# A change to a kernel

A Trainium2 kernel in Tile. Each change is traced through the code before it is run; then its result is given, and at the end why.

## The reference

~~~python
import numpy as np
import jax
import jax.numpy as jnp
def _softmax(x, axis=-1):
    return jax.nn.softmax(x, axis=axis)
def _gelu(x):
    return jax.nn.gelu(x, approximate=True)
def _silu(x):
    return jax.nn.silu(x)
def _sigmoid(x):
    return jax.nn.sigmoid(x)
def _layernorm(x, axis=-1, eps=1e-5):
    m = jnp.mean(x, axis=axis, keepdims=True)
    v = jnp.var(x, axis=axis, keepdims=True)
    return (x - m) / jnp.sqrt(v + eps)
def _scatter_add(tgt, idx, src, axis=0):
    return tgt.at[idx].add(src)
def _segment_sum(src, seg, n):
    return jax.ops.segment_sum(src, seg, n)
kernel_name = 'mk_adj_seq_d1_adj_256_870abe'
def setup_inputs(seed: int = 0):
    np.random.seed(seed)
    _w = jnp.asarray
    def _rec_inputs():
        import jax
        import jax.numpy as jnp
        _gk = jax.random.key(seed)
        x = -9.806e-05 + 1 * jax.random.normal(jax.random.fold_in(_gk, 1), (16, 1024, 256), jnp.float32)
        _a = jax.random.bernoulli(jax.random.fold_in(_gk, 2), 0.00390625, (1024, 1024))
        _a = jnp.logical_or(_a, jnp.swapaxes(_a, -1, -2))
        _a = jnp.logical_or(_a, jnp.eye(1024, dtype=bool))
        _af = _a.astype(jnp.float32)
        _af = _af * jax.random.uniform(jax.random.fold_in(_gk, 3), (1024, 1024), jnp.float32, 0.05, 0.189921)
        adj = _af
        return x, adj
    x, adj = _rec_inputs()
    def _L0_gnn_setup():
        import jax, jax.numpy as jnp
        import numpy as np
        B, C, D = (16, 128, 256)
        key = jax.random.key(seed)
        ks = jax.random.split(key, 12)
        s = 0.05
        return {'h_t': jax.random.normal(ks[0], (B, C, D), jnp.float32), 'A_a': jax.random.normal(ks[1], (C, C), jnp.float32) * s, 'A_m': jax.random.normal(ks[2], (C, C), jnp.float32) * s, 'W1': jax.random.normal(ks[3], (2 * D, D), jnp.float32) * s, 'b1': jax.random.normal(ks[4], (D,), jnp.float32) * s, 'W2': jax.random.normal(ks[5], (D, 1), jnp.float32) * s, 'b2': jax.random.normal(ks[6], (1,), jnp.float32) * s, 'Wa': jax.random.normal(ks[7], (D, D), jnp.float32) * s, 'ba': jax.random.normal(ks[8], (D,), jnp.float32) * s, 'Wm': jax.random.normal(ks[9], (D, D), jnp.float32) * s, 'bm': jax.random.normal(ks[10], (D,), jnp.float32) * s, 'beta1': jnp.float32(1.0), 'beta2': jnp.float32(1.0), 'beta3': jnp.float32(1.0)}
    _L0_gnn_all = _L0_gnn_setup()
    _L0_gnn_in = {k: v for k, v in _L0_gnn_all.items() if k in ('W1', 'b1', 'W2', 'b2', 'Wa', 'ba', 'Wm', 'bm', 'beta1', 'beta2', 'beta3', )}
    del _L0_gnn_all
    return {
        "x": x,
        "adj": adj,
        "L0_gnn_W1": _L0_gnn_in["W1"],
        "L0_gnn_b1": _L0_gnn_in["b1"],
        "L0_gnn_W2": _L0_gnn_in["W2"],
        "L0_gnn_b2": _L0_gnn_in["b2"],
        "L0_gnn_Wa": _L0_gnn_in["Wa"],
        "L0_gnn_ba": _L0_gnn_in["ba"],
        "L0_gnn_Wm": _L0_gnn_in["Wm"],
        "L0_gnn_bm": _L0_gnn_in["bm"],
        "L0_gnn_beta1": _L0_gnn_in["beta1"],
        "L0_gnn_beta2": _L0_gnn_in["beta2"],
        "L0_gnn_beta3": _L0_gnn_in["beta3"],
    }
def reference(x, adj, L0_gnn_W1, L0_gnn_b1, L0_gnn_W2, L0_gnn_b2, L0_gnn_Wa, L0_gnn_ba, L0_gnn_Wm, L0_gnn_bm, L0_gnn_beta1, L0_gnn_beta2, L0_gnn_beta3):
    import jax
    import jax.numpy as jnp
    def _L0_gnn_ref(h_t, A_a, A_m, W1, b1, W2, b2, Wa, ba, Wm, bm, beta1, beta2, beta3):
        import jax, jax.numpy as jnp
        import numpy as np
        B, C, D = (16, 128, 256)
        d = h_t.shape[-1]
        pre_u = jnp.einsum('bud,dk->buk', h_t, W1[:d])
        pre_v = jnp.einsum('bvd,dk->bvk', h_t, W1[d:])
        hidden = jax.nn.relu(pre_u[:, :, None, :] + pre_v[:, None, :, :] + b1)
        S = jax.nn.sigmoid(jnp.einsum('buvk,ko->buvo', hidden, W2)[..., 0] + b2[0])
        a_t = jnp.einsum('buv,bud->bvd', S * A_a, h_t)
        m_t = jnp.einsum('uv,bud->bvd', A_m, h_t) * h_t
        z_t = beta1 * h_t + beta2 * (jnp.einsum('bvd,de->bve', a_t, Wa) + ba) + beta3 * (jnp.einsum('bvd,de->bve', m_t, Wm) + bm)
        return z_t
    x = _L0_gnn_ref(x, adj, adj, L0_gnn_W1, L0_gnn_b1, L0_gnn_W2, L0_gnn_b2, L0_gnn_Wa, L0_gnn_ba, L0_gnn_Wm, L0_gnn_bm, L0_gnn_beta1, L0_gnn_beta2, L0_gnn_beta3)
    return x
~~~

## The kernel

This version passes the check below.

~~~python
from contextlib import ExitStack
import concourse.bass as bass
import concourse.tile as tile
from concourse import bass_isa, mybir
from concourse._compat import with_exitstack
FP = mybir.dt.float32
FR = mybir.dt.float32r
I32 = mybir.dt.int32
AF = mybir.ActivationFunctionType
ALU = mybir.AluOpType
AX = mybir.AxisListType
P = 128
@with_exitstack
def kernel_body(
    ctx: ExitStack,
    tc: tile.TileContext,
    x: bass.AP,
    xT: bass.AP,
    adj: bass.AP,
    adjT: bass.AP,
    W1: bass.AP,
    b1: bass.AP,
    W2: bass.AP,
    b2: bass.AP,
    Wa: bass.AP,
    ba: bass.AP,
    Wm: bass.AP,
    bm: bass.AP,
    beta1: bass.AP,
    beta2: bass.AP,
    beta3: bass.AP,
    out: bass.AP,
):
    nc = tc.nc
    B, N, D = x.shape
    NT = N // P
    DC = D // P
    GB = 4
    NG = B // GB
    GD = GB * D
    W = 64
    NW = P // W
    TW = 5
    E = TW * P
    S = 24
    U = W // 2
    V = 16
    FROM = [0, 11, 24, 37, 48]
    NEW = [0] + [v + V for v in FROM[:-1]]
    RC = 4 + S
    BIG = float(N * N)
    assert D == 256 and DC == 2 and NW == 2 and S % 8 == 0 and FROM[-1] + V == W and len(FROM) == TW
    const = ctx.enter_context(tc.tile_pool(name="const", bufs=1))
    dram = ctx.enter_context(tc.tile_pool(name="dram", bufs=1, space=bass.MemoryType.DRAM))
    table = [dram.tile([N, 2 * GD], FP, name=f"table{g}") for g in range(NG)]
    adj_flat = adjT.rearrange("v (u one) -> (v u) one", one=1)
    x_rows = x.rearrange("b n d -> n b d")
    xT_rows = xT.rearrange("b (c p) n -> p (b c) n", p=P)
    def load_rows(src, n, name, engine=nc.scalar, at_=None):
        t = const.tile([P, n], FP, name=name) if at_ is None else at_
        engine.dma_start(t, bass.AP(tensor=src.tensor, offset=src.offset, ap=[[0, P], [1, n]]))
        return t
    def load_weights(src, name, engine=nc.scalar):
        t = const.tile([P, DC, D], FP, name=name)
        engine.dma_start(t, src.rearrange("(c p) k -> p c k", p=P))
        return t
    w_u = load_weights(W1[0:D], "w_u")
    def fixed(shape, name, dt=FP):
        return const.tile(shape, dt, name=name)
    ones = fixed([P, 2], "ones")
    nc.vector.memset(ones[:, 0:1], 1.0)
    nc.vector.memset(ones[:, 1:2], -1.0)
    nc.scalar.activation(fixed([P, 2], "gated"), ones, AF.Sigmoid)
    ukey = fixed([P, N], "ukey")
    nc.vector.tensor_tensor_scan(ukey, ones[:, 0:1].to_broadcast([P, N]), ones[:, 1:2].to_broadcast([P, N]),
                                 float(N + 1), ALU.mult, ALU.add)
    upto = fixed([P, E], "upto")
    nc.vector.tensor_scalar(upto, ukey[:, :E], -1.0, float(N), ALU.mult, ALU.add)
    rows32 = fixed([P, 32], "rows32")
    nc.vector.transpose(rows32, upto[:, :32])
    row = rows32[:, 0:1]
    for q in range(1, P // 32):
        sl = slice(32 * q, 32 * q + 32)
        nc.vector.tensor_scalar(row[sl], row[sl], float(32 * q), None, ALU.add)
    sides = fixed([P, NW], "sides")
    nc.vector.tensor_scalar(sides[:, 0:1], row, float(W), None, ALU.is_lt)
    nc.vector.tensor_scalar(sides[:, 1:2], row, float(W), None, ALU.is_ge)
    late = sides[:, 1:2]
    inw = fixed([P, 1], "inw")
    nc.vector.scalar_tensor_tensor(inw, late, -float(W), row, ALU.mult, ALU.add)
    bounds = fixed([P, 2, TW], "bounds")
    for j in range(TW):
        nc.gpsimd.memset(bounds[:, 0, j:j + 1], float(NEW[j]))
        nc.gpsimd.memset(bounds[:, 1, j:j + 1], float(FROM[j]))
    reached = fixed([P, TW], "reached")
    nc.vector.tensor_scalar(reached, bounds[:, 0, :], inw, None, ALU.is_le)
    start_ = fixed([P, TW], "start_")
    nc.vector.tensor_scalar(start_, upto[:, :TW], float(P), BIG, ALU.mult, ALU.add)
    nc.vector.tensor_tensor(start_, start_, reached, ALU.mult)
    nc.vector.tensor_scalar(start_, start_, -BIG, None, ALU.add)
    until = fixed([P, 1], "until")
    nc.vector.tensor_scalar(bounds[:, 1, :], bounds[:, 1, :], inw, None, ALU.is_le, ALU.add, accum_out=until)
    nc.vector.tensor_scalar(until, until, float(P), None, ALU.mult)
    place = fixed([P, TW, V], "place")
    for j in range(TW):
        nc.gpsimd.tensor_copy(place[:, j, :], upto[:, FROM[j]:FROM[j] + V])
    ident = fixed([P, P], "ident")
    nc.vector.tensor_scalar(ident, upto[:, :P], row, None, ALU.is_equal)
    slot, nth = fixed([P, E], "slot"), upto[:, :S]
    known = fixed([P, 3], "known")
    nc.vector.tensor_scalar(known[:, 0:1], row, float(N), -BIG, ALU.mult, ALU.add)
    nc.gpsimd.tensor_copy(known[:, 1:2], inw)
    nc.gpsimd.memset(known[:, 2:3], float(N + 1))
    for j in range(TW):
        for half in range(2):
            nc.gpsimd.tensor_copy(
                slot[:, j * P + half * W:j * P + half * W + W].rearrange("p (e f g) -> p e f g", e=2, f=8),
                upto[:, j * P:(j + 1) * P].rearrange("p (e g half f) -> p half e f g", e=2, g=4, half=2)[:, half ^ j % 2])
    spot = fixed([P, 2], "spot")
    before = fixed([P, P], "before")
    for j in range(2):
        nc.vector.scalar_tensor_tensor(before, slot[:, j * P:(j + 1) * P], float(-j * P), ident, ALU.add, ALU.mult,
                                       accum_out=spot[:, j:j + 1])
    nc.vector.tensor_scalar(before, upto[:, :P], row, None, ALU.is_gt)
    nc.vector.tensor_scalar(before[:, W:], before[:, W:], late, None, ALU.mult)
    slot_of = fixed([P, NW, TW], "slot_of")
    for j in range(2):
        nc.vector.tensor_scalar(slot_of[:, 0, j::2], upto[:, j:TW:2], float(P), spot[:, j:j + 1], ALU.mult, ALU.add)
    nc.vector.tensor_copy(slot_of[:, 1, :], slot_of[:, 0, :])
    nc.gpsimd.tensor_scalar(slot, slot, 0.5, None, ALU.add)
    unit = fixed([P, P], "unit", FR)
    nc.vector.tensor_scalar(unit, upto[:, :P], 0.0, None, ALU.is_ge)
    edge = fixed([P, 1], "edge")
    nc.vector.tensor_scalar(edge, inw, 0.0, None, ALU.is_equal)
    def spread(parts, v):
        nc.vector.tensor_copy(parts, v)
        nc.vector.tensor_tensor(parts[W:], v[W:], parts[W:].bitcast(FP), ALU.subtract)
        nc.vector.tensor_scalar(parts, parts.bitcast(FP), edge, None, ALU.mult)
    b1_p = fixed([P, D], "b1_p", FR)
    bias_p = fixed([P, D], "bias_p", FR)
    uidx = const.tile([P, NT * NW, TW], I32, name="uidx")
    vidx = const.tile([P, NT * NW, TW], I32, name="vidx")
    val = const.tile([P, NT * NW, TW], FP, name="val")
    onehot = const.tile([P, NT * NW, TW, V], mybir.dt.bfloat16, name="onehot")
    whose = const.tile([P, NT * NW, E], mybir.dt.uint8, name="whose")
    thr = const.tile([P, NT], FP, name="thr")
    rest = const.tile([P, NT], FP, name="rest")
    taken = const.tile([P, NT], FP, name="taken")
    nc.gpsimd.memset(val, 0.0)
    turns = const.tile([P, NT + 1], I32, name="turns")
    main = ctx.enter_context(ExitStack())
    gat = main.enter_context(tc.tile_pool(name="gat", bufs=1))
    one = main.enter_context(tc.tile_pool(name="one", bufs=1))
    big = main.enter_context(tc.tile_pool(name="big", bufs=2))
    hts = main.enter_context(tc.tile_pool(name="hts", bufs=1))
    wk = main.enter_context(tc.tile_pool(name="wk", bufs=3))
    lst = ExitStack()
    lists_done = lst.close
    lst = lst.enter_context(tc.tile_pool(name="lst", bufs=1))
    psc = main.enter_context(tc.tile_pool(name="psc", bufs=2, space=bass.MemoryType.PSUM))
    psa = main.enter_context(tc.tile_pool(name="psa", bufs=1, space=bass.MemoryType.PSUM))
    psm = main.enter_context(tc.tile_pool(name="psm", bufs=3, space=bass.MemoryType.PSUM))
    def small(name):
        return psm.tile([P, 512], FP, name="misc")
    def aside(vt):
        return psc.tile([P, GD], FP, name="pc") if vt < EARLY - 1 else small("pl")
    NF = 8
    at_slot, free = {}, list(range(NF))
    EARLY = 4
    fetched = []
    for i in range(NF):
        fetched.append(gat.tile([P, 2 * GD], FP, name=f"fetched{i}"))
    for unset in (fetched[NF - 3][:, :GD], fetched[NF - 2], fetched[NF - 1][:, GD:]):
        nc.gpsimd.memset(unset, 0.0)
    Rs = [lst.tile([P, RC], FP, name=f"R{i}") for i in range(EARLY)]
    for R in Rs:
        nc.gpsimd.tensor_copy(R[:, 1:4], known)
    def lists(vt):
        key = fetched[vt + 1][:, :N] if vt < EARLY else lst.tile([P, N], FP, name="key", bufs=1)
        nc.sync.dma_start(key, adjT[vt * P:(vt + 1) * P, :])
        yield "load"
        R = Rs[vt % EARLY]
        top = R[:, 4:]
        unread = whose[:, vt * NW:(vt + 1) * NW, :].rearrange("p w e -> p (w e)")[:, :N]
        for c in range(0, N, N if vt < EARLY else N // 2):
            c = slice(c, c + (N if vt < EARLY else N // 2))
            nc.vector.scalar_tensor_tensor(key[:, c], key[:, c], 0.0, ukey[:, c], ALU.not_equal, ALU.mult)
            yield "op"
        yield "slot"
        nc.scalar.activation(unread, key, AF.Sign, accum_out=rest[:, vt:vt + 1])
        yield "cut"
        cand = lst.tile([P, N // P, 8], FP, name="cand", bufs=2)
        for c in range(N // P):
            nc.vector.max(cand[:, c, :], key[:, c * P:(c + 1) * P])
            if c < N // P - 1:
                yield "op"
        yield "cut"
        cut = lst.tile([P, 1], FP, name="cut", bufs=2)
        nc.vector.tensor_reduce(cut, cand[:, :, 7], AX.X, ALU.max)
        yield "op"
        keys = cand.rearrange("p c e -> p (c e)")
        nc.vector.scalar_tensor_tensor(keys, keys, cut, keys, ALU.is_ge, ALU.mult)
        yield "op"
        for s in range(0, S, 8):
            nc.vector.max(top[:, s:s + 8], keys)
            yield "op"
            if s + 8 < S:
                nc.vector.scalar_tensor_tensor(keys, keys, top[:, s + 7:s + 8], keys, ALU.is_lt, ALU.mult)
                yield "op"
        used = lst.tile([P, S + 1], FP, name="used", bufs=4)
        many = lst.tile([P, 1], FP, name="many", bufs=4)
        nc.vector.tensor_scalar(used[:, :S], top, 0.0, None, ALU.is_gt, ALU.add, accum_out=many)
        yield "op"
        ahead_ = lst.tile([P, TW], FP, name="ahead", bufs=4)
        nc.vector.tensor_scalar(ahead_, reached, many, None, ALU.mult)
        yield "step"
        pw = aside(vt)
        nc.tensor.matmul(pw[:, :TW], before, ahead_, start=True, stop=False)
        nc.tensor.matmul(pw[:, :TW], ident, start_, start=False, stop=True)
        yield "wait"
        first = R[:, 0:1]
        nc.vector.tensor_reduce(first, pw[:, :TW], AX.X, ALU.max)
        yield "op"
        held = taken[:, vt:vt + 1]
        nc.vector.tensor_scalar(held, first, -1.0, until, ALU.mult, ALU.add)
        yield "op"
        nc.vector.tensor_scalar(held, held, 0.0, many, ALU.max, ALU.min)
        yield "op"
        span = lst.tile([P, 2], FP, name="span", bufs=4)
        nc.vector.tensor_scalar(span[:, 0:1], held, 0.5, None, ALU.mult)
        yield "op"
        nc.vector.scalar_tensor_tensor(span[:, 1:2], held, -0.5, first, ALU.mult, ALU.subtract)
        yield "cut"
        nc.vector.scalar_tensor_tensor(used, upto[:, :S + 1], held, R[:, 3:], ALU.is_equal, ALU.mult,
                                       accum_out=thr[:, vt:vt + 1])
        yield "op"
        RR = lst.tile([P, NW, RC], FP, name="RR", bufs=2)
        nc.vector.tensor_tensor(RR, R.unsqueeze(1).to_broadcast([P, NW, RC]), sides.unsqueeze(2).to_broadcast([P, NW, RC]),
                                ALU.mult)
        mark = lst.tile([P, E], FP, name="made", bufs=1)
        few = lst.tile([P, E], mybir.dt.uint8, name="few", bufs=2)
        yield "slot"
        nc.scalar.activation(mark, slot, AF.Abs, bias=span[:, 1:2])
        nc.scalar.activation(mark, mark, AF.Sign, bias=span[:, 0:1], scale=-1.0)
        nc.scalar.activation(mark, mark, AF.Relu)
        yield "step"
        nc.scalar.copy(few, mark)
        for w in range(NW):
            for h in range(2):
                nc.sync.dma_start(whose[h * W:(h + 1) * W, vt * NW + w, :], few[w * W:(w + 1) * W])
        pe = aside(vt)
        for j in range(TW):
            nc.tensor.matmul(pe[:, j * NW * RC:(j + 1) * NW * RC], mark[:, j * P:(j + 1) * P],
                             RR.rearrange("p w r -> p (w r)"), start=True, stop=True)
        M = NW * TW
        L = lst.tile([P, M, RC], FP, name="L", bufs=2)
        nc.scalar.copy(L.rearrange("p (w j) r -> p w j r", w=NW),
                       pe[:, :M * RC].rearrange("p (j w r) -> p w j r", w=NW, r=RC))
        yield "wait"
        s_of = lst.tile([P, M], FP, name="s_of", bufs=2)
        nc.vector.tensor_tensor(s_of, slot_of.rearrange("p w j -> p (w j)"), L[:, :, 0], ALU.subtract)
        yield "op"
        eq = lst.tile([P, M, S], FP, name="eq", bufs=1)
        nc.vector.tensor_tensor(eq, nth.unsqueeze(1).to_broadcast([P, M, S]),
                                s_of.unsqueeze(2).to_broadcast([P, M, S]), ALU.is_equal)
        yield "op"
        nc.vector.tensor_tensor(eq, eq, L[:, :, 4:], ALU.mult)
        yield "op"
        k_of = lst.tile([P, M], FP, name="k_of", bufs=2)
        nc.vector.tensor_reduce(k_of, eq, AX.X, ALU.add)
        yield "op"
        sl = slice(vt * NW, (vt + 1) * NW)
        nc.vector.tensor_scalar(uidx[:, sl].rearrange("p w j -> p (w j)"), k_of, -1.0, float(N), ALU.mult, ALU.add)
        yield "op"
        nc.vector.tensor_tensor(k_of, L[:, :, 1], k_of, ALU.subtract)
        yield "op"
        nc.vector.tensor_scalar(vidx[:, sl].rearrange("p w j -> p (w j)"), k_of, BIG + N + vt * P * N, None, ALU.add)
        yield "op"
        wanted.extend((i, j) for i in range(vt * NW, (vt + 1) * NW) for j in range(TW))
        yield "cut"
        col = L.rearrange("p (w j) r -> p w j r", w=NW)
        nc.vector.tensor_tensor(
            onehot[:, sl], place.unsqueeze(1).to_broadcast([P, NW, TW, V]),
            col[:, :, :, 2:3].to_broadcast([P, NW, TW, V]), ALU.is_equal)
    wanted = []
    def fetch_val(n):
        for i, j in wanted[:n]:
            nc.gpsimd.indirect_dma_start(
                out=val[:, i, j:j + 1], out_offset=None, in_=adj_flat,
                in_offset=bass.IndirectOffsetOnAxis(ap=vidx[:, i, j:j + 1], axis=0),
                bounds_check=N * N - 1, oob_is_err=False)
        del wanted[:n]
    longest = const.tile([P, NT], FP, name="longest")
    def count_rest():
        most = const.tile([P, 1], FP, name="most")
        nc.vector.tensor_reduce(most, longest, AX.X, ALU.max)
        nc.vector.tensor_copy(turns[:, :NT], longest)
        nc.vector.tensor_copy(turns[:, NT:], most)
    due = {}
    def after(step, f):
        due.setdefault(step, []).append(f)
    FIRST = 6
    order = [(g, vt) for some in (range(FIRST), range(FIRST, NT)) for g in range(2) for vt in some]
    again = [(g, vt) for g in range(2) for vt in range(FIRST, NT)]
    order += [(g, vt) for g in range(2, NG) for vt in range(NT)]
    hTs = {}
    NH = NT + 2
    def hT_places(pool, n, first=0):
        return [pool.tile([P, GB, DC, P], FP, name=f"hT{first + i}") for i in range(n)]
    wide = hts.tile([P, GB, DC, N], FP, name="wide")
    hT_free = hT_places(hts, NH - NT)
    flat = list(hT_free)
    def drop_hT(k, step=None):
        t = hTs.pop(k)
        if step is None:
            hT_free.append(t)
        else:
            after(step, lambda: hT_free.append(t))
    def load_hT(k, engine=nc.sync):
        g, nt = k
        hTs[k] = hT_free.pop(0)
        engine.dma_start(hTs[k].rearrange("p b c n -> p (b c) n"),
                         xT_rows[:, g * GB * DC:(g + 1) * GB * DC, nt * P:(nt + 1) * P])
    def copy_h(k, engine=nc.scalar):
        g, nt = k
        engine.dma_start(table[g][nt * P:(nt + 1) * P, GD:].rearrange("n (b d) -> n b d", b=GB),
                            x_rows[nt * P:(nt + 1) * P, g * GB:(g + 1) * GB, :])
    def half_product(p, hT, wt, h, begun):
        for bb in range(2):
            for i in range(DC):
                nc.tensor.matmul(p[:, bb * D:(bb + 1) * D], hT[:, 2 * h + bb, i, :], wt[:, i, :],
                                 start=(i == 0 and not begun), stop=(i == DC - 1), skip_group_check=begun)
    def add_row(p, parts):
        nc.tensor.matmul(p, unit, parts.unsqueeze(1).to_broadcast([P, 2, D]),
                         start=True, stop=False, skip_group_check=True)
    behind = []
    def copied(step, t, p):
        if ROOM <= step < BS * T - 4 and step % T in BEHIND or step == BS * T - 7:
            behind.append((t, p))
        else:
            nc.scalar.copy(t, p)
    def rows(k, tab=None):
        g, nt = k
        for h in range(2):
            step = yield
            c = slice(2 * h * D, (2 * h + 2) * D)
            p = small("p")
            half_product(p, hTs[k], w_u, h, False)
            t = big.tile([P, 2 * D], FP, name=f"tab{h}") if tab is None else tab[:, c]
            copied(step, t, p)
            if h == 1 and k in again:
                drop_hT(k, step + 1 if tab is None else None)
            if tab is None:
                after(step + 1, lambda t=t, c=c: nc.sync.dma_start(table[g][nt * P:(nt + 1) * P, c], t))
        if tab is not None:
            after(step + 1, lambda: nc.sync.dma_start(table[g][nt * P:(nt + 1) * P, :GD], tab))
    cuts = {}
    def halves(k):
        X = cuts[k] = [big.tile([P, GD], FR, name="X", bufs=3)]
        if k >= APART:
            for h in range(2):
                step = yield
                c = slice(2 * h * D, (2 * h + 2) * D)
                p = small("p")
                add_row(p, b1_p)
                half_product(p, hTs[order[k]], w_v, h, True)
                nc.scalar.copy(X[0][:, c], p)
                step = yield
                nc.tensor.matmul(p, minus[0], X[0][:, c], start=False, stop=True, skip_group_check=True)
                if h == 0:
                    X.append(big.tile([P, GD], FR, name="X", bufs=3))
                copied(step, X[1][W:, c], X[0][W:, c].bitcast(FP))
                for w in range(NW):
                    copied(step, X[w][(1 - w) * W:(2 - w) * W, c], p[w * W:(w + 1) * W])
            return
        low = one.tile([P, GD], FP, name="low")
        for h in range(2):
            step = yield
            c = slice(2 * h * D, (2 * h + 2) * D)
            p = small("p")
            add_row(p, b1_p)
            half_product(p, hTs[order[k]], w_v, h, True)
            nc.scalar.copy(X[0][:, c], p)
            nc.scalar.copy(low[:, c], p)
        after(step + (2 if k else 1), lambda: nc.vector.tensor_tensor(low, low, X[0].bitcast(FP), ALU.subtract))
        step = yield
        X.append(big.tile([P, GD], FR, name="X", bufs=3))
        copied(step, X[1][W:], X[0][W:].bitcast(FP))
        for w in range(NW):
            step = yield
            copied(step, X[w][(1 - w) * W:(2 - w) * W], low[w * W:(w + 1) * W])
    engines = mybir.EngineType
    main.enter_context(tc.manual_schedule(
        engines={engines.PE, engines.DVE, engines.Activation, engines.Pool, engines.SP}))
    def do(step):
        for f in due.pop(step, ()):
            f()
    def go(gen, step):
        try:
            gen.send(step)
        except StopIteration:
            pass
    T = TW * NW
    BS = NG * NT
    EVS = 3
    ROOM, MORE, LISTS, AHEAD = 10, 3, 110, 14
    BEHIND = (5, 6, 7, 8)
    APART, minus = 24, []
    def where(n):
        k, s = divmod(n, T)
        w, j = divmod(s, TW)
        return k, *order[k], w, j
    def fetch(n):
        k, g, vt, w, j = where(n)
        at_slot[n] = free.pop(0)
        nc.gpsimd.indirect_dma_start(
            out=fetched[at_slot[n]], out_offset=None, in_=table[g],
            in_offset=bass.IndirectOffsetOnAxis(ap=uidx[:, vt * NW + w, j:j + 1], axis=0),
            bounds_check=N - 1, oob_is_err=False)
    def whole(pieces):
        return (said for said in pieces if said not in ("op", "slot"))
    made = [whole(lists(vt)) if vt < EARLY else lists(vt) for vt in range(NT)]
    turn = [(g, vt) for g in range(2) for vt in (*range(FIRST, NT), *range(FIRST))]
    tabs = [fetched[0][:, :GD], fetched[NF - 1][:, :GD], *(f[:, GD:] for f in fetched)]
    for nt in range(NT):
        hTs[0, nt] = wide[:, :, :, nt * P:(nt + 1) * P]
    for b in range(GB):
        nc.sync.dma_start(wide[:, b], xT_rows[:, b * DC:(b + 1) * DC, :])
        for vt in ((), (0, 1), (2,), (3,))[b]:
            next(made[vt])
    w_v = load_weights(W1[D:2 * D], "w_v", nc.sync)
    spare_ = hT_free.pop()
    spare = spare_.rearrange("p b c n -> p b (c n)")
    b1_b = load_rows(b1, D, "b1_b", nc.sync, spare[:, 0])
    w2_b = load_rows(W2, D, "w2_b", nc.sync)
    b2_b = load_rows(b2, 1, "b2_b", nc.sync)
    COPIES = 4
    for i in range(COPIES):
        copy_h(turn[i], nc.sync)
    script = ("r r 0 0", "r r 1 0 0", "r r 1", "r 0 0", "r r 1", "0 2 r 1", "0 0 r r", "1 2 r 1", "v r r 2", "r 1 3",
              "h 2 1 1", "h 2 2 3", "f 2 2 2 k w h h h", "m 3 w 3 3 3 s")
    begun_rows = {}
    marks, pcs, accs, evs, hbs, LTs, lefts = {}, {}, {}, {}, {}, {}, {}
    def load_mark(q):
        marks[q] = big.tile([P, E], FR, name="mark")
        nc.scalar.copy(marks[q], whose[:, order[q // NW][1] * NW + q % NW, :])
    def warm(times):
        acc = psa.tile([P, 2, D], FP, name="acc")
        for i in range(times):
            nc.tensor.matmul(acc, unit, b1_p.unsqueeze(1).to_broadcast([P, 2, D]), start=True, stop=True)
    def scale_bias():
        nc.vector.tensor_scalar(ba_b, ba_b, be2, None, ALU.mult)
        nc.vector.scalar_tensor_tensor(bias, bias, be3, ba_b, ALU.mult, ALU.add)
        spread(bias_p, bias)
        nc.vector.tensor_scalar(ba_c, ba_c, be2, None, ALU.mult)
        nc.vector.scalar_tensor_tensor(bias_c, bias_c, be3, ba_c, ALU.mult, ALU.add)
        hT_free.append(spare_)
    m = 0
    piece = None
    parts = halves(0)
    for t, turns_ in enumerate(script):
        step = t - 100
        do(step)
        for c in turns_.split():
            if c == "r":
                k = turn[m % NT]
                if m < NT:
                    begun_rows[k] = rows(k, tabs[m])
                    next(begun_rows[k])
                go(begun_rows[k], step)
                if m > NT and m - NT + COPIES <= NT:
                    copy_h(turn[m - NT + COPIES - 1], nc.sync)
                m += 1
            elif c == "h":
                go(parts, step)
            elif c == "v":
                fetch_val(3)
                spread(b1_p, b1_b)
                next(parts)
            elif c == "f":
                for n in range(NF):
                    fetch(n)
                    if n > 2:
                        fetch_val(1)
                bias = load_rows(bm, D, "bias", nc.sync, spare[:, 1])
                ba_b = load_rows(ba, D, "ba_b", nc.sync, spare[:, 2])
                bias_c, ba_c = fixed([P, DC], "bias_c"), fixed([P, DC], "ba_c")
                nc.sync.dma_start(bias_c, bm.rearrange("(c p) -> p c", p=P))
                nc.sync.dma_start(ba_c, ba.rearrange("(c p) -> p c", p=P))
                be1 = load_rows(beta1, 1, "be1", nc.sync)
                be2 = load_rows(beta2, 1, "be2", nc.sync)
                be3 = load_rows(beta3, 1, "be3", nc.sync)
            elif c == "k":
                load_hT(turn[NT])
            elif c == "s":
                scale_bias()
            elif c == "m":
                load_mark(0)
            elif c == "w":
                warm(6)
            else:
                next(made[int(c)], None)
    do(len(script) - 100)
    def scale_weights():
        nc.scalar.activation(w_a, w_a, AF.Copy, scale=be2)
        nc.scalar.activation(w_m, w_m, AF.Copy, scale=be3)
    def expand(n):
        k, g, vt, w, j = where(n)
        pcs[n] = psc.tile([P, GD], FP, name="pc")
        for h in range(2):
            c = slice(2 * h * D, (2 * h + 2) * D)
            nc.tensor.matmul(pcs[n][:, c], marks[n // TW][:, j * P:(j + 1) * P], cuts[k][w][:, c],
                             start=True, stop=True)
    def left_adj(n):
        k, g, vt, w, j = where(n)
        i = vt * NW + w
        lefts[n] = wk.tile([P, 2 * GB - 1, V], FP, name="left", bufs=5)
        nc.scalar.activation(lefts[n][:, 1::GB, :],
                             onehot[:, vt * NW + w, j, :].unsqueeze(1).to_broadcast([P, GB // 2, V]),
                             AF.Copy, scale=val[:, vt * NW + w, j:j + 1])
    running = []
    def piece_of(r, n):
        said = next(r[0], None)
        if said is None:
            running.remove(r)
        else:
            r[1:] = said not in ("slot", "step"), n + {"load": 8, "wait": 2, "slot": 1, "step": 1}.get(said, 0)
    def fill(n, gap=True):
        for r in running:
            if r[1] == gap and r[2] <= n:
                piece_of(r, n)
                break
    def add(n):
        t = fetched[at_slot[n]][:, :GD]
        nc.vector.tensor_tensor(t, t, pcs.pop(n), ALU.add)
    def gate(n):
        t = fetched[at_slot[n]][:, :GD].rearrange("p (b d) -> p b d", b=GB)
        sc = wk.tile([P, GB], FP, name="sc")
        for b in range(GB):
            fill(n)
            nc.vector.scalar_tensor_tensor(t[:, b, :], t[:, b, :], 0.0, w2_b,
                                           ALU.max, ALU.mult, accum_out=sc[:, b:b + 1])
        gt = wk.tile([P, GB], FP, name="gt")
        nc.scalar.activation(gt, sc, AF.Sigmoid, bias=b2_b)
        if n + 1 < total:
            left_adj(n + 1)
        for b in range(GB):
            nc.scalar.activation(lefts[n][:, 2 * b, :], lefts[n][:, 1 + b // 2 * GB, :],
                                 AF.Copy, scale=gt[:, b:b + 1])
    def aggregate(n):
        left, f = lefts.pop(n), fetched[at_slot[n]]
        i, r = divmod(n, 2)
        if r == 0:
            accs[i] = psa.tile([P, 2, D], FP, name="acc")
        for b in range(GB):
            nc.tensor.matmul(accs[i][b * 2 * V:(b + 1) * 2 * V, r, :],
                             left[:, 2 * b - b % 2:2 * b - b % 2 + 2].rearrange("p k v -> p (k v)"),
                             f[:, GD + b * D:GD + (b + 1) * D], start=(r == 0), stop=True, skip_group_check=True)
    def pair_end(i):
        evs[i] = one.tile([P, 2, D], FP, name=f"ev{i % EVS}")
        nc.scalar.copy(evs[i], accs.pop(i))
    def turn_over(k, w, q, step):
        if w == 0 and q == 0:
            LTs[k] = one.tile([P, GB, 2, DC, P], FP, name="LT")
        LT = LTs[k]
        apart = k == BS - 1 and w == NW - 1
        n = k * T + w * TW
        def turn(c, of, v0, v1):
            pt = small("pt").rearrange("p (k v) -> p k v", v=W)
            for j in of:
                i, r = divmod(n + j, 2)
                nc.tensor.matmul(pt[:, :, FROM[j]:FROM[j] + V], evs[i][:, r, c * P:(c + 1) * P], ident,
                                 is_transpose=True, start=(j == of[0]), stop=True, skip_group_check=True)
            copied(step, LT[:, :, :, c, w * W + v0:w * W + v1].rearrange("p b k v -> p (b k) v"), pt[:, :, v0:v1])
        if apart:
            of = [j for j, v in enumerate(FROM) if v < (q + 1) * U and v + V > q * U]
            for c in range(DC):
                turn(c, of, q * U, (q + 1) * U)
            v = slice(w * W + q * U, w * W + (q + 1) * U)
        else:
            turn(q, range(TW), 0, W)
            if not q:
                return
            v = slice(w * W, (w + 1) * W)
        def times_h():
            m = LT.rearrange("p (b two) k c n -> p b (two k c) n", two=2)[:, :, DC:3 * DC, v]
            h = hTs[order[k]].rearrange("p (b two) c n -> p b (two c) n", two=2)[:, :, :, v]
            nc.vector.tensor_tensor(m, m, h, ALU.mult)
            if apart and q == 1:
                drop_hT(order[k])
        after(step + (1 if k == BS - 1 or w else 2), times_h)
    def block_end(k):
        g, vt = order[k]
        LT, hT = LTs[k], hTs[order[k]]
        def scale_h():
            for e in range(DC):
                nc.scalar.activation(hT[:, :, e, :], hT[:, :, e, :], AF.Identity, scale=be1, bias=bias_c[:, e:e + 1])
        def turned_h(pz, h):
            for bb in range(2):
                for e in range(DC):
                    nc.tensor.matmul(pz[:, bb * D + e * P:bb * D + (e + 1) * P], hT[:, 2 * h + bb, e, :], ident,
                                     is_transpose=True, start=False, stop=True, skip_group_check=True)
        step = yield
        if k < BS - 2:
            scale_h()
        for h in range(2):
            for i, wt in ((1, w_a), (0, w_m)):
                step = yield
                if k == BS - 2 and h == i == 0:
                    scale_h()
                if i:
                    pz = small("pz")
                elif k < BS - 2:
                    turned_h(pz, h)
                for bb in range(2):
                    for c in range(DC):
                        nc.tensor.matmul(pz[:, bb * D:(bb + 1) * D], LT[:, 2 * h + bb, i if bb else 1 - i, c, :], wt[:, c, :],
                                         start=(i == 1 and bb == 0 and c == 0), stop=True, skip_group_check=True)
            if k == BS - 2:
                turned_h(pz, h)
            o = big.tile([P, 2, D], FP, name="z", bufs=4)
            copied(step, o.rearrange("p b d -> p (b d)"), pz)
            b = g * GB + 2 * h
            after(step + 1, lambda o=o, b=b: nc.sync.dma_start(
                out[b:b + 2, vt * P:(vt + 1) * P, :].rearrange("b p d -> p b d"), o))
        del LTs[k]
        drop_hT(order[k], step + 1)
    tails = [(0, W, 0), (0, W, 1), (W, U, 2), (W + U, U, 3)]
    def tail_rows(t, v, m, f):
        g, vt = order[BS - 1]
        for i in range(P // m):
            b = g * GB + i + (f * P // m if m == W else 0)
            yield hbs[BS - 1][i * m:(i + 1) * m, f, :], t[b, vt * P + v:vt * P + v + m, :]
    pzs = []
    def with_bias(p, parts):
        nc.tensor.matmul(p, unit, bias_p.unsqueeze(1).to_broadcast([P, 2, D]), start=True, stop=False, skip_group_check=True)
        pzs.extend(p[:, i * 2 * D // parts:] for i in range(parts))
    def tail(parts, step):
        LT, hb = LTs[BS - 1], hbs[BS - 1]
        v, m, f = parts[0]
        c = P // m
        n = len(parts) * D
        pz = pzs.pop(0)
        for i, wt in ((1, w_a), (0, w_m)):
            for r in range(len(parts)):
                for d in range(DC):
                    for b in range(c):
                        bb = r * c + b
                        nc.tensor.matmul(pz[b * m:(b + 1) * m, r * D:(r + 1) * D], LT[:, bb, i if bb % 2 else 1 - i, d, v:v + m],
                                         wt[:, d, :], start=False, stop=(i == 0 and d == DC - 1), skip_group_check=True)
            if i:
                step = yield
        def add():
            z = hb[:, f:f + len(parts), :]
            nc.vector.scalar_tensor_tensor(z, z, be1, pz[:, :n].rearrange("p (r d) -> p r d", d=D), ALU.mult, ALU.add)
            for part in parts:
                for i, (z, o) in enumerate(tail_rows(out, *part)):
                    (nc.scalar if i % 2 else nc.sync).dma_start(o, z)
        after(step + 1, add)
    advance = {0: (3,), 2: (3,), 4: (3,)}
    start_list = dict(zip((7, 14, 44, 82), range(EARLY, NT)))
    at, pending = {}, []
    def plan(blocks, ns):
        for k, pieces in zip(blocks, ns):
            pending.append((pieces[0], k))
            at.update((n, k) for n in pieces)
    plan(turn[NT:], ((4, 6), (9, 11), (13, 18), (19, 21), (23, 28), (29, 31), (33, 38), (39, 41)))
    for g, first in ((2, 60), (3, 140)):
        plan([(g, vt) for vt in range(NT)], ((first + 9 + 10 * i, first + 14 + 10 * i) for i in range(NT)))
    pending.extend((order.index(k) * T - T + 1, k) for k in again)
    pending.sort()
    ending = parts = piece = last = None
    def made_rows(n):
        nonlocal piece, last
        while pending and (pending[0][1] in hTs or hT_free and pending[0][0] - (AHEAD if n >= T else 6) <= n):
            k = pending.pop(0)[1]
            if k not in hTs:
                load_hT(k, nc.sync)
        if n in at:
            if at[n] != last:
                last = at[n]
                copy_h(last, nc.sync)
                piece = rows(last)
                next(piece)
            go(piece, n)
    def products(n, k, s):
        nonlocal ending, parts
        made_rows(n)
        if n < ROOM and s in (7, 8):
            turn_over(k, 0, s - 7, n)
        if k + 1 < BS and s in ((0, 1, 2, 5) if k + 1 >= APART else (0, 2, 5, 6, 7) if n >= ROOM else (0, 2, 3, 5, 6)):
            if s == 0:
                parts = halves(k + 1)
                next(parts)
            go(parts, n)
        if s == 8 and n >= ROOM:
            for q in range(2):
                turn_over(k, 0, q, n)
        early = 2 * (k == BS - 1)
        if s + early in (4, 5, 6, 7) and k:
            if s + early == 4:
                ending = block_end(k - 1)
                next(ending)
                go(ending, n)
            go(ending, n)
        if s + early // 2 == 2 and k:
            for q in range(2):
                turn_over(k - 1, 1, q, n)
    for n in range(2):
        expand(n)
    left_adj(0)
    total = BS * T
    ahead = NF
    add(0)
    def refill():
        nonlocal ahead
        while free and ahead < total:
            fetch(ahead)
            ahead += 1
    def gather_in(n):
        aggregate(n)
        free.append(at_slot.pop(n))
        refill()
        fetch_val(1 + (n % 3 == 0))
        if n % 2:
            ends.append(n // 2)
    def pair_ends():
        while ends:
            pair_end(ends.pop(0))
    done, ends = 0, []
    def gather_to(last_in):
        nonlocal done
        while done < min(last_in, total):
            gather_in(done)
            done += 1
    for n in range(total - 3):
        k, s = divmod(n, T)
        if n < ROOM:
            gather_to(n - 1)
        pair_ends()
        if n % TW == (n < ROOM) and n // TW + 1 < total // TW:
            load_mark(n // TW + 1)
        expand(n + 2)
        if n >= ROOM:
            fill(n, False)
        products(n, k, s)
        if n >= ROOM and n % 2 == 0:
            gather_to(n)
        add(n + 1)
        gate(n)
        while behind:
            nc.scalar.copy(*behind.pop(0))
        do(n)
        if n == 0:
            for i in advance[0]:
                next(made[i], None)
            load_hT(turn[NT + 1])
            next(made[EARLY])
            w_a, w_m = load_weights(Wa, "w_a", nc.sync), load_weights(Wm, "w_m", nc.sync)
            after(10, scale_weights)
        if n == total - 6:
            hbs[BS - 1] = next(t for t in hT_free if t in flat).rearrange("p b c n -> p b (c n)")
            for v, m, f in tails:
                for h, o in tail_rows(x, v, m, f):
                    nc.sync.dma_start(h, o)
        for i in advance.get(n, ()) if n else ():
            next(made[i], None)
        if n in start_list:
            running.append([made[start_list[n]], True, n])
            piece_of(running[-1], n)
        if n < ROOM:
            fill(n, False)
        if n == LISTS:
            assert not running and all(next(x, None) is None for x in made)
            lists_done()
            more = main.enter_context(tc.tile_pool(name="more", bufs=1))
            flat.extend(hT_places(more, MORE, NH))
            hT_free.extend(flat[-MORE:])
            minus.append(more.tile([P, P], FR, name="minus"))
            nc.vector.tensor_scalar(minus[0], ident, -1.0, None, ALU.mult)
        if n == 120:
            nc.vector.tensor_tensor(rest, rest, taken, ALU.subtract)
            nc.gpsimd.partition_all_reduce(longest, rest, P, bass_isa.ReduceOp.max)
            after(n + 12, count_rest)
    k, n = BS - 1, total - 3
    pair_ends()
    expand(n + 2)
    for q in range(2):
        turn_over(k, 0, q, n - 1)
    gather_to(n)
    add(n + 1)
    gate(n)
    n += 1
    with_bias(small("pz"), 1)
    end = tail(tails[:2], n)
    next(end)
    gather_to(n)
    pair_ends()
    add(n + 1)
    do(n - 1)
    go(end, n)
    with_bias(psc.tile([P, GD], FP, name="pc")[:, :2 * D], 2)
    gate(n)
    do(n)
    n += 1
    gather_to(n)
    gate(n)
    turn_over(k, 1, 0, n - 1)
    gather_to(total)
    pair_ends()
    do(n)
    end = tail(tails[2:3], n)
    next(end)
    turn_over(k, 1, 1, n)
    go(end, n)
    n += 1
    end = tail(tails[3:], n)
    next(end)
    do(n)
    go(end, n)
    do(n + 1)
    assert not due and not hTs and all(next(x, None) is None for x in made)
    main.close()
    any_left = nc.values_load(turns[0:1, NT:NT + 1], min_val=0, max_val=N,
                              skip_runtime_bounds_check_because="a count of at most N")
    with tc.If(any_left > 0):
        with ExitStack() as s2:
            fb = s2.enter_context(tc.tile_pool(name="fb", bufs=1))
            fw = s2.enter_context(tc.tile_pool(name="fw", bufs=2))
            b1_f = load_rows(b1, D, "fb_b1", nc.sync, fb.tile([P, D], FP, name="fb_b1"))
            fps = s2.enter_context(tc.tile_pool(name="fps", bufs=1, space=bass.MemoryType.PSUM))
            for vt in range(NT):
                hb = fb.tile([P, B, D], FP, name="fb_h")
                nc.sync.dma_start(hb, x_rows[vt * P:(vt + 1) * P, :, :])
                pvb = fb.tile([P, B, D], FP, name="fb_pv")
                for b in range(B):
                    hT = fw.tile([P, DC, P], FP, name="fb_hT")
                    nc.sync.dma_start(hT, xT_rows[:, b * DC:(b + 1) * DC, vt * P:(vt + 1) * P])
                    pp = fps.tile([P, D], FP, name="fb_pp")
                    for c in range(DC):
                        nc.tensor.matmul(pp, hT[:, c, :], w_v[:, c, :], start=(c == 0), stop=(c == DC - 1))
                    nc.vector.tensor_tensor(pvb[:, b, :], pp, b1_f, ALU.add)
                adj_b = fb.tile([P, N], FP, name="fb_adj")
                nc.sync.dma_start(adj_b, adjT[vt * P:(vt + 1) * P, :])
                key = fb.tile([P, N], FP, name="fb_key")
                nc.vector.scalar_tensor_tensor(key, adj_b, 0.0, ukey, ALU.not_equal, ALU.mult)
                nc.vector.scalar_tensor_tensor(key, key, thr[:, vt:vt + 1], key, ALU.is_lt, ALU.mult)
                am = fb.tile([P, 2, B, D], FP, name="fb_am")
                nc.vector.memset(am, 0.0)
                f = fb.tile([P, 2 * GD], FP, name="fb_f")
                nc.vector.memset(f, 0.0)
                n_turns = nc.values_load(turns[0:1, vt:vt + 1], min_val=0, max_val=N,
                                         skip_runtime_bounds_check_because="a count of at most N")
                with tc.For_i(0, n_turns, 1):
                    top = fw.tile([P, 8], FP, name="fb_top")
                    nc.vector.max(top, key)
                    idx = fw.tile([P, 1], I32, name="fb_idx")
                    nc.vector.tensor_scalar(idx, top[:, 0:1], -1.0, float(N), ALU.mult, ALU.add)
                    v1 = fw.tile([P, 1], FP, name="fb_val")
                    pick = fw.tile([P, N], FP, name="fb_pick", bufs=1)
                    nc.vector.scalar_tensor_tensor(pick, ukey, top[:, 0:1], adj_b, ALU.is_equal, ALU.mult,
                                                   accum_out=v1)
                    nc.vector.scalar_tensor_tensor(key, key, top[:, 0:1], key, ALU.is_lt, ALU.mult)
                    for g in range(NG):
                        nc.gpsimd.indirect_dma_start(
                            out=f, out_offset=None, in_=table[g],
                            in_offset=bass.IndirectOffsetOnAxis(ap=idx, axis=0),
                            bounds_check=N - 1, oob_is_err=False)
                        sc = fw.tile([P, GB], FP, name="fb_sc")
                        for b in range(GB):
                            hid = fw.tile([P, D], FP, name="fb_hid")
                            nc.vector.tensor_tensor(hid, f[:, b * D:(b + 1) * D], pvb[:, g * GB + b, :], ALU.add)
                            nc.vector.scalar_tensor_tensor(hid, hid, 0.0, w2_b, ALU.max, ALU.mult,
                                                           accum_out=sc[:, b:b + 1])
                        wt = fw.tile([P, GB], FP, name="fb_wt")
                        nc.scalar.activation(wt, sc, AF.Sigmoid, bias=b2_b)
                        nc.vector.tensor_scalar(wt, wt, v1, None, ALU.mult)
                        for b in range(GB):
                            hu = f[:, GD + b * D:GD + (b + 1) * D]
                            gb = g * GB + b
                            nc.vector.scalar_tensor_tensor(am[:, 0, gb, :], hu, v1, am[:, 0, gb, :],
                                                           ALU.mult, ALU.add)
                            nc.vector.scalar_tensor_tensor(am[:, 1, gb, :], hu, wt[:, b:b + 1], am[:, 1, gb, :],
                                                           ALU.mult, ALU.add)
                nc.vector.tensor_tensor(am[:, 0], am[:, 0], hb, ALU.mult)
                ob = out[:, vt * P:(vt + 1) * P, :].rearrange("b p d -> p b d")
                nc.sync.dma_start(hb, ob)
                for b in range(B):
                    pt = fps.tile([P, 2, DC, P], FP, name="fb_pt")
                    lt = fw.tile([P, 2, DC, P], FP, name="fb_lt")
                    for k in range(2):
                        for c in range(DC):
                            nc.tensor.transpose(pt[:, k, c, :], am[:, k, b, c * P:(c + 1) * P], ident)
                    nc.vector.tensor_copy(lt, pt)
                    pz = fps.tile([P, D], FP, name="fb_pz")
                    for k, w in enumerate((w_m, w_a)):
                        for c in range(DC):
                            nc.tensor.matmul(pz, lt[:, k, c, :], w[:, c, :],
                                             start=(k == 0 and c == 0), stop=(k == 1 and c == DC - 1))
                    nc.vector.tensor_tensor(hb[:, b, :], pz, hb[:, b, :], ALU.add)
                nc.sync.dma_start(ob, hb)
_W = ["W1", "b1", "W2", "b2", "Wa", "ba", "Wm", "bm", "beta1", "beta2", "beta3"]
_OUTS = [((16, 1024, 256), "float32")]
def kernel(**inputs):
    import numpy as _np
    import concourse.bacc as _bacc
    import concourse.tile as _tile
    from concourse import mybir as _mybir
    from concourse.bass_utils import run_bass_kernel_spmd as _run
    nc = _bacc.Bacc("TRN2", target_bir_lowering=False, num_devices=1)
    x, adj = _np.asarray(inputs["x"]), _np.asarray(inputs["adj"])
    laid = {"x": x, "xT": x.transpose(0, 2, 1), "adj": adj, "adjT": adj.T}
    for name in _W:
        a = _np.asarray(inputs["L0_gnn_" + name])
        laid[name] = a if name in ("W1", "Wa", "Wm") else a.reshape(-1)
    arrays, args = {}, []
    for name, a in laid.items():
        a = _np.ascontiguousarray(a)
        arrays[f"in_{name}_dram"] = a
        args.append(nc.dram_tensor(f"in_{name}_dram", a.shape, _mybir.dt.from_np(a.dtype), kind="ExternalInput").ap())
    for i, (shape, dtype) in enumerate(_OUTS):
        dt = _mybir.dt.from_np(_np.dtype(dtype))
        args.append(nc.dram_tensor(f"out_{i}_dram", shape, dt, kind="ExternalOutput").ap())
    with _tile.TileContext(nc) as tc:
        kernel_body(tc, *args)
    r = _run(nc, [arrays], core_ids=[0])
    return r.results[0]["out_0_dram"]
~~~

## The check

Each version is built for the chip and then run in the instruction-level simulator with its race detector on. The run must end, and the outputs must be finite and agree with the reference within bounds. A version can fail by a data race, a semaphore race, a deadlock, NaN or inf, wrong values, a read of memory that it has not written, or a refusal by the build. The simulator fills memory that was never written with NaN and refuses most reads of bytes that still belong to an earlier tile. Tile gives a tile its slot at its first write; tiles of one tag take their slots in the order in which the code first writes them, while other ready work may be reordered; a deadlock over slots is found when the kernel is built.

## Change 1, to the kernel above

~~~diff
--- before.py
+++ after.py
@@ -299,10 +299,9 @@
     due = {}
     def after(step, f):
         due.setdefault(step, []).append(f)
-    FIRST = 6
-    order = [(g, vt) for some in (range(FIRST), range(FIRST, NT)) for g in range(2) for vt in some]
-    again = [(g, vt) for g in range(2) for vt in range(FIRST, NT)]
-    order += [(g, vt) for g in range(2, NG) for vt in range(NT)]
+    TWICE = 2
+    order = [(g, vt) for g in range(NG) for vt in range(NT)]
+    again = [(1, vt) for vt in range(NT - TWICE, NT)]
     hTs = {}
     NH = NT + 2
     def hT_places(pool, n, first=0):
@@ -403,7 +402,7 @@
     T = TW * NW
     BS = NG * NT
     EVS = 3
-    ROOM, MORE, LISTS, AHEAD = 10, 3, 110, 14
+    ROOM, MORE, LISTS, AHEAD = 10, 3, 70, 14
     BEHIND = (5, 6, 7, 8)
     APART, minus = 24, []
     def where(n):
@@ -420,7 +419,7 @@
     def whole(pieces):
         return (said for said in pieces if said not in ("op", "slot"))
     made = [whole(lists(vt)) if vt < EARLY else lists(vt) for vt in range(NT)]
-    turn = [(g, vt) for g in range(2) for vt in (*range(FIRST, NT), *range(FIRST))]
+    turn = [(g, vt) for g in range(2) for vt in (*range(NT - TWICE, NT), *range(NT - TWICE))]
     tabs = [fetched[0][:, :GD], fetched[NF - 1][:, :GD], *(f[:, GD:] for f in fetched)]
     for nt in range(NT):
         hTs[0, nt] = wide[:, :, :, nt * P:(nt + 1) * P]
@@ -524,7 +523,7 @@
         if said is None:
             running.remove(r)
         else:
-            r[1:] = said not in ("slot", "step"), n + {"load": 8, "wait": 2, "slot": 1, "step": 1}.get(said, 0)
+            r[1:] = said not in ("slot", "step"), n + {"load": 5, "wait": 2, "slot": 1, "step": 1}.get(said, 0)
     def fill(n, gap=True):
         for r in running:
             if r[1] == gap and r[2] <= n:
@@ -658,13 +657,13 @@
                     (nc.scalar if i % 2 else nc.sync).dma_start(o, z)
         after(step + 1, add)
     advance = {0: (3,), 2: (3,), 4: (3,)}
-    start_list = dict(zip((7, 14, 44, 82), range(EARLY, NT)))
+    start_list = dict(zip((4, 11, 24, 37), range(EARLY, NT)))
     at, pending = {}, []
     def plan(blocks, ns):
         for k, pieces in zip(blocks, ns):
             pending.append((pieces[0], k))
             at.update((n, k) for n in pieces)
-    plan(turn[NT:], ((4, 6), (9, 11), (13, 18), (19, 21), (23, 28), (29, 31), (33, 38), (39, 41)))
+    plan(turn[NT:], ((4, 6), (9, 13), (19, 23), (29, 33), (39, 43), (49, 53), (59, 61), (63, 69)))
     for g, first in ((2, 60), (3, 140)):
         plan([(g, vt) for vt in range(NT)], ((first + 9 + 10 * i, first + 14 + 10 * i) for i in range(NT)))
     pending.extend((order.index(k) * T - T + 1, k) for k in again)
~~~

### Trace

1. The hunks, in order.
- Hunk 1: `FIRST` goes and `TWICE = 2` comes. `order` becomes g-major, (0,0)..(0,7), (1,0)..(3,7). `again` shrinks to (1,6), (1,7). This touches the `hTs` places.
- Hunk 2: `LISTS` goes from 110 to 70, so the `lst` pool closes earlier and `more` opens earlier.
- Hunk 3: `turn` is respelled with `NT - TWICE`.
- Hunk 4: the "load" delay goes from 8 to 5.
- Hunk 5: list starts become (4, 11, 24, 37). The steps for the g=1 `rows` become `(4, 6), (9, 13), (19, 23), ... (59, 61), (63, 69)`. This touches the `at` dict, `pending`, `table[1]`, the `key` tag and the `misc` PSUM slots.

2. New names. `NT - TWICE` is 6, so `turn` is still 6, 7, 0..5 for each g. `tabs` and the script then run as before. A search for remaining uses of `FIRST` finds none outside the replaced lines, so the names resolve.

3. Do the `hT` places suffice without freeing (0,6) and (0,7) at startup?
- `hT_free` starts with two places. `spare_` takes one, and "k" loads (1,6) into the other. "s" returns `spare_`, and n=0 loads (1,7) into it.
- (1,6) drops at do(7), after its pieces 4 and 6. (1,7) drops at do(14), after 9 and 13.
- (1,0) has 19-14=5, and with n>=10 it loads at n=10. (1,1) loads at 15. (0,0) drops at do(18), because `block_end(0)` ends at n=17, so (1,2) can load at 25.
- (1,3) loads at 35 after the drop at 28, (1,4) at 45 after 38, and (1,5) at 49 after 48, all before their first pieces.
- At n=70 three more places arrive, 13 in all. Near n=128 the places held are (1,3) until its drop at 128, (1,4), (1,5), (1,6), (2,0)..(2,7) and then (1,7). That peaks at 13, and `hT_free and ...` delays any load beyond it. (1,7) is needed at 140 for `halves`.
- The places hold.

4. Are lists 4..7 ready, and can the single `key` buffer jam? `fill` runs up to four gap pieces a step.
- List 4 starts at n=4. Its second chunk is at 5, Sign at 6, maxes at 7 and 8 (the last read of `key`), `ahead_` at 11, `pw` at 12, its reduce at 14, the Abs/Sign piece at 16, `pe` at 17 and `uidx` at 20.
- List 5 issues its key load at the end of n=11, three steps after list 4's last key read. Its Sign is at 18, maxes finish at 22, and `uidx` comes at 33.
- Lists 6 and 7 repeat this 13 steps apart: key loads at 24 and 37, the previous reads ending at 22 and 35, `uidx` at 46 and 59.
- `fetch(40)`, `fetch(50)`, `fetch(60)` and `fetch(70)` come after gather_in(32), (42), (52) and (62), that is around n=34, 44, 54 and 64. All are later than the index writes.
- `onehot` of list 7 is traced at n=60. At n==70 `running` is empty and every generator ended, so the assertion at `LISTS` holds.

5. Is `val` in time? List 7 extends `wanted` at n=59. `gather_in` then issues 2 items at n=60, 3 at 62, 3 at 64 and 2 at 66. The last of the ten precedes `left_adj(70)` in gate(69). This is satisfied.

6. Does `pw` starve `misc`, which has three slots?
- List 4's `pw` is written at n=12 and read by DVE in gate(14). In products(12) come `p`, `pt` and `pt`, so the second `pt` needs a slot while `pw` is live.
- If slots rotated strictly, that matmul would wait for gate(14). gate(14) follows add(15), whose expand(15) sits behind the blocked matmul: a cycle.
- Strict rotation is contradicted by the passing code itself. From APART on, `p` is written at s=2 and held to s=5, while two `pt` and then a `pz` at s=4 are written. Rotation would make that `pz` wait for a matmul issued after it.
- Slots therefore come from whichever is free. Here `p` frees through the directly issued `nc.scalar.copy(X[0][:, c], p)` and the `low` copy, so no cycle forms.
- The other `pw` steps (25, 38, 51) leave two circulating slots, each freed within its step or just after gate.

7. Is every half of `table[1]` made? `plan` does `at.update((n, k) for n in pieces)`, a dict from step to block.
- First call: at[4], at[6] = (1,6); at[9], at[13] = (1,7); at[19], at[23] = (1,0); ...; at[59], at[61] = (1,4); at[63], at[69] = (1,5).
- Second call: `for g, first in ((2, 60), (3, 140))` with `first + 9 + 10 * i, first + 14 + 10 * i`. For g=2 and i=0 the pieces are 69 and 74.
- So at[69] is overwritten: (1,5) becomes (2,0). In the old plan the last g=1 step was 41, so there was no clash.

8. Following that through `made_rows`.
- n=63: `at[n] != last`, so `copy_h((1,5))`, `piece = rows(last)`, `next(piece)`, `go(piece, 63)`. The h=0 half is made, and its DMA into columns 0:512 is issued at do(64).
- n=69: at[69] is (2,0), which differs from `last`. `piece = rows((2,0))` replaces the generator, and its h=0 runs.
- n=74: h=1 of (2,0) runs.
- The generator of (1,5) is dropped at its second yield. Its h=1 product and the write `table[g][nt * P:(nt + 1) * P, c]` with c = 512:1024 never occur.
- Nothing catches it: (1,5) is not in `again`, so its place is dropped by `block_end` anyway. The final assertion checks `due`, `hTs` and `made`, but not `piece`.

9. Who else writes table[1][640:768, 512:1024]? `copy_h` writes only columns from GD=1024 up. Startup `rows` with `tabs` writes only `table[0]`. No other line writes these bytes, so the DRAM keeps its NaN fill.

10. Who reads them? From block 8 (n=80) `fetch` gathers whole 2*GD rows of `table[1]` by `uidx`. Neighbours u in 640..767 occur for nearly every destination tile, and certainly for vt=5 through the diagonal. `add(n)` adds `pcs` to NaN, and if the `max` with 0.0 in `gate` keeps a NaN, `gate` carries it through the relu product, its sum and the Sigmoid into `lefts` and the aggregate matmul.

11. Weighing. Places, lists, values and PSUM slots close. The overwritten at[69] is certain on every schedule. The build sees a partly written DRAM tile with a runtime-indexed gather, so the forecast is that it builds and that the never-written half shows as NaN during g=1 (batches 6 and 7 of the output). A direct refusal of the unwritten read is the second possibility.

Verdict before the run: it produces NaN or inf (chance of passing: 4 in 100).

### Result

The version produced NaN or inf.

~~~text
NonfiniteError: table1_61 has 4608 nan elements, 1.7578125% of the runs that the gather moves
~~~

## Trying a fix

Step 7 already found it: `at[69]`, the second piece of (1, 5), is overwritten by the first piece of (2, 0). The message's `table1_61` is `table[1]`; 4608 NaN elements are 9 gathered rows of the 512 columns left unwritten, and 1.7578125% is 4608 of 128 * 2048. The second piece needs an unclaimed step.

~~~diff
--- before.py
+++ after.py
@@ -664,5 +664,5 @@
             pending.append((pieces[0], k))
             at.update((n, k) for n in pieces)
-    plan(turn[NT:], ((4, 6), (9, 13), (19, 23), (29, 33), (39, 43), (49, 53), (59, 61), (63, 69)))
+    plan(turn[NT:], ((4, 6), (9, 13), (19, 23), (29, 33), (39, 43), (49, 53), (59, 61), (63, 68)))
     for g, first in ((2, 60), (3, 140)):
         plan([(g, vt) for vt in range(NT)], ((first + 9 + 10 * i, first + 14 + 10 * i) for i in range(NT)))
~~~

Step 68 belongs to no other piece, so (1, 5) is finished and its write issued at `do(69)`, before `fetch(80)` around n=74. Later plans start at 69 and 149 without clashes. At s=8 the product and two transposes need three `misc` slots, all free there, as at 28 in the passing kernel. The 13 `hT` places suffice through n=155. A later fault hidden by the NaN is the remaining risk, and a small one. Chance of passing: 90 in 100.

The patched version passed the check.

The run confirms that moving the last piece to 68 removes the NaN in the simulator; the patched version was not run on a chip. It cures the fault, since the missing half is now computed and written. It keeps every hunk and moves one piece a step earlier. The hunks ran together, so the run proves none of them alone. `at.update` would still drop a clashing key silently.

## Why change 1 failed

The deciding rule is in the code: `at` keeps one block per step, and `made_rows` replaces `piece` whenever that block changes, finished or not. A block is therefore finished only if no other block takes one of its keys and no other block's key lies between its two. The kernel before change 1 kept to both.

A chip would be harmed (not run): the product is missing from the program, so the gather would use whatever those DRAM bytes held.

The trace in hindsight. The forecast reached the real cause. Steps 7 and 8 decided it, and step 9 closed the search for another writer. On recount, one clause is false: the end of step 6 has each slot freed within its step or just after gate, but `block_end` writes a `pz` at s=4 and another at s=6 and holds each into the next step, so around the `pw` of n=25 one slot stays held across steps. Only one `pz` is live at a time there, so step 6's conclusion stands. Step 10 has the NaN carried "through the relu product" if the `max` keeps it, which no run shows: the message stops at the gather. Step 6 rests on an inference about how slots are chosen, drawn from the passing code. The patched version leaves the place, list, `val` and `pw` timings of steps 3 to 6 unchanged and moves only the second piece of (1,5); its pass settles those doubts for the simulator. The trace named no second fault.

To carry over. When a change moves steps that are keys of a shared schedule dict, list the keys of every call that fills it and look for duplicates, and for a key of one block between the keys of another. Then check whether replacing a half-run generator drops a write that no final assertion counts.
